# A change to a kernel

A Trainium2 kernel in Tile for eight cores. Each change is traced through the code before it is run; then its result is given, and at the end why.

## The inputs

From the reference program:

~~~python
kernel_name = 'mk_seq_postln_d1_jaxref_r4_73cf97'
~~~

The reference program's inputs, by name, type and shape, before any split over the cores:

~~~text
L0_attn_hidden_states: bfloat16 [2, 1024, 512]
L0_attn_Wq: bfloat16 [512, 2048]
L0_attn_Wk: bfloat16 [512, 2048]
L0_attn_Wv: bfloat16 [512, 2048]
L0_attn_Wo: bfloat16 [2048, 512]
L0_ffn_w_router: bfloat16 [512]
L0_ffn_wq: bfloat16 [512, 2048]
L0_ffn_bq: bfloat16 [2048]
L0_ffn_wk: bfloat16 [512, 1024]
L0_ffn_bk: bfloat16 [1024]
L0_ffn_wv: bfloat16 [512, 1024]
L0_ffn_bv: bfloat16 [1024]
L0_ffn_wo: bfloat16 [2048, 512]
L0_ffn_w_gate: bfloat16 [512, 2048]
L0_ffn_w_up: bfloat16 [512, 2048]
L0_ffn_w_down: bfloat16 [2048, 512]
L0_ffn_ln1_w: bfloat16 [512]
L0_ffn_ln2_w: bfloat16 [512]
~~~

## The kernel

This version passes the check below.

~~~python
import numpy as np
import concourse.bass as bass
from concourse import mybir
BF = mybir.dt.bfloat16
F16 = mybir.dt.float16
F32 = mybir.dt.float32
U32 = mybir.dt.uint32
ACT = mybir.ActivationFunctionType
ALU = mybir.AluOpType
AX = mybir.AxisListType
ALL = ("core_a", "core_b", "hbm")
def input_shard_spec():
    return {
        "L0_attn_Wq": (None, ALL),
        "L0_attn_Wk": (None, ALL),
        "L0_attn_Wv": (None, ALL),
        "L0_ffn_wq": (None, ALL),
        "L0_ffn_bq": (ALL,),
        "L0_ffn_wk": (None, ALL),
        "L0_ffn_bk": (ALL,),
        "L0_ffn_wv": (None, ALL),
        "L0_ffn_bv": (ALL,),
    }
def _tables():
    pos = np.arange(1024, dtype=np.float32)
    inv = (1.0 / 10000.0 ** (np.arange(0, 128, 2, dtype=np.float32) / np.float32(128))).astype(np.float32)
    ang = (pos[:, None] * inv[None, :]).astype(np.float32)
    cs = np.concatenate([np.cos(ang)] * 2 + [np.sin(ang)] * 2, axis=1).reshape(8, 128, 256)
    tok = (np.arange(8)[:, None, None] * 128 + np.arange(128)[None, :, None] + np.array([0, 1024])[None, None, :])
    j = (np.arange(8)[None, :] * 128 + np.arange(128)[:, None])
    thr = np.zeros((8, 128, 8, 128), np.float32)
    for r in range(8):
        i = r * 128 + np.arange(128)
        thr[r] = np.where(j[:, :, None] < i[None, None, :], 1e-37, 0.0)
    return cs.astype(np.float16), tok.astype(np.float16), thr
def kernel(tc, ins, outs):
    import ml_dtypes
    nc = tc.nc
    out = outs[0]
    x = ins["L0_attn_hidden_states"]
    G8 = [list(range(8))]
    SC = 128.0 ** -0.5
    cs_np, tok_np, thr_np = _tables()
    cs_d = nc.inline_tensor(cs_np, name="cs_table")
    tok_d = nc.inline_tensor(tok_np, name="tok_table")
    thr_d = nc.inline_tensor(thr_np.astype(ml_dtypes.bfloat16), name="thr_table")
    eye = np.eye(128, dtype=np.float32)
    eyeb_d = nc.inline_tensor(eye.astype(ml_dtypes.bfloat16), name="eye_bf")
    eyeh_d = nc.inline_tensor(eye.astype(np.float16), name="eye_h")
    eyef_d = nc.inline_tensor(eye, name="eye_f")
    iota_d = nc.inline_tensor(np.broadcast_to(np.arange(128, dtype=np.float32), (128, 128)).copy(), name="iota_f")
    corner = np.zeros((128, 2, 64), np.float32)
    corner[64:, 0, :] = -1e30
    corner[:64, 1, :] = -1e30
    corner_d = nc.inline_tensor(corner.astype(ml_dtypes.bfloat16), name="corner")
    selm = np.zeros((128, 2, 128), np.float16)
    selm[0, 0, :] = 1.0
    selm[1:3, 1, :] = 1.0
    selm_d = nc.inline_tensor(selm, name="selm")
    nc.scalar.preload_act_table_set("natural_log_exp_and_others")
    with tc.sbuf_pool(name="w", bufs=1) as wp, tc.psum_pool(name="ps", bufs=2) as pp:
        pid = nc.sync.partition_id()
        def load(shape, dt, name, src, eng=None):
            t = wp.tile(shape, dt, name=name)
            (eng or nc.sync).dma_start(out=t[:], in_=src)
            return t
        eyeb = load([128, 128], BF, "eyeb", eyeb_d[:, :], nc.scalar)
        xx = wp.tile([128, 8192], BF, name="xx", tag="big")
        x0 = xx[:, 0:4096].rearrange("p (t d) -> p t d", d=512)
        xT0 = xx[:, 4096:8192].rearrange("p (k t) -> p k t", t=1024)
        x0v = x[0, :, :].rearrange("(t p) d -> p t d", p=128)
        nc.sync.dma_start(out=x0[:, 0:2, :], in_=x0v[:, 0:2, :])
        wqkv = [wp.tile([128, 4, 256], BF, name=f"w{nm}_sb") for nm in "qkv"]
        def loadw(i, eng):
            nm = ("L0_attn_Wq", "L0_attn_Wk", "L0_attn_Wv")[i]
            eng.dma_start(out=wqkv[i][:], in_=ins[nm].rearrange("(k p) n -> p k n", p=128))
        loadw(0, nc.scalar)
        loadw(1, nc.scalar)
        nc.sync.dma_start(out=x0[:, 2:4, :], in_=x0v[:, 2:4, :])
        nc.sync.dma_start(out=x0[:, 4:6, :], in_=x0v[:, 4:6, :])
        nc.sync.dma_start(out=x0[:, 6:8, :], in_=x0v[:, 6:8, :])
        loadw(2, nc.scalar)
        cornerb = load([128, 2, 64], BF, "cornerb", corner_d[:, :, :])
        eyeh = load([128, 128], F16, "eyeh", eyeh_d[:, :])
        xr = load([128, 2, 512], BF, "xr", x[:, bass.ds(pid * 128, 128), :].rearrange("b p d -> p b d"))
        cst = load([128, 256], F16, "cst", cs_d[bass.ds(pid, 1), :, :].rearrange("a p d -> (a p) d"))
        tok = load([128, 2], F16, "tok", tok_d[bass.ds(pid, 1), :, :].rearrange("a p d -> (a p) d"))
        wo_sb = wp.tile([128, 16, 512], BF, name="wo_sb")
        thr = load([128, 8, 128], BF, "thr", thr_d[bass.ds(pid, 1), :, :, :].rearrange("a p r d -> (a p) r d"))
        eyef = load([128, 128], F32, "eyef", eyef_d[:, :])
        iota = load([128, 128], F32, "iota", iota_d[:, :])
        selt = load([128, 2, 128], F16, "selt", selm_d[:, :, :])
        wr = load([128, 512], BF, "wr", ins["L0_ffn_w_router"][:].partition_broadcast(128))
        ln_bf = wp.tile([128, 2, 4], BF, name="ln_bf")
        nc.sync.dma_start(out=ln_bf[:, 0, :], in_=ins["L0_ffn_ln1_w"].rearrange("(k p) -> p k", p=128))
        nc.sync.dma_start(out=ln_bf[:, 1, :], in_=ins["L0_ffn_ln2_w"].rearrange("(k p) -> p k", p=128))
        fin_w = wp.tile([128, 4, 512], BF, name="fin_w", tag="t4")
        nc.sync.dma_start(out=fin_w[:, :, 0:256], in_=ins["L0_ffn_wq"].rearrange("(k p) n -> p k n", p=128))
        nc.sync.dma_start(out=fin_w[:, :, 256:384], in_=ins["L0_ffn_wk"].rearrange("(k p) n -> p k n", p=128))
        nc.sync.dma_start(out=fin_w[:, :, 384:512], in_=ins["L0_ffn_wv"].rearrange("(k p) n -> p k n", p=128))
        bias_r = wp.tile([1, 384], BF, name="bias_r")
        nc.sync.dma_start(out=bias_r[:, 0:256], in_=ins["L0_ffn_bq"][:].unsqueeze(0))
        nc.sync.dma_start(out=bias_r[:, 256:384], in_=ins["L0_ffn_bk"][:].unsqueeze(0))
        bv_bf = wp.tile([128, 1], BF, name="bv_bf")
        nc.sync.dma_start(out=bv_bf[:], in_=ins["L0_ffn_bv"].rearrange("(h p) -> p h", p=128))
        fwo_sb = wp.tile([128, 16, 512], BF, name="fwo_sb")
        wg_sb = wp.tile([128, 4, 2048], BF, name="wg_sb")
        wd_sb = wp.tile([128, 16, 512], BF, name="wd_sb")
        def pieces(dst, nm, pat):
            src = ins[nm].rearrange(pat, p=128)
            n = dst.shape[1] // 4
            return [(dst[:, n * i : n * (i + 1), :], src[:, n * i : n * (i + 1), :]) for i in range(4)]
        bulk = pieces(wo_sb, "L0_attn_Wo", "(h p) n -> p h n") + pieces(fwo_sb, "L0_ffn_wo", "(h p) n -> p h n")
        bulk += pieces(wg_sb, "L0_ffn_w_gate", "(k p) n -> p k n") + pieces(wd_sb, "L0_ffn_w_down", "(h p) n -> p h n")
        def load_after(inst, n):
            for _ in range(min(n, len(bulk))):
                dst, src = bulk.pop(0)
                d = nc.sync.dma_start(out=dst, in_=src)
                tc.add_manual_dep(
                    d.ins,
                    inst.ins.name,
                    mybir.DependencyInfo(mybir.DependencyClass.Sync, mybir.DependencyReason.DATA),
                    reason="the weights leave the queues free for the exchanges",
                )
        ones_f = wp.tile([128, 128], F32, name="ones_f")
        nc.gpsimd.memset(ones_f[:], 1.0)
        ones_h = wp.tile([128, 1], F16, name="ones_h")
        nc.gpsimd.memset(ones_h[:], 1.0)
        mean_h = wp.tile([128, 128], F16, name="mean_h")
        nc.gpsimd.memset(mean_h[:], 1.0 / 512.0)
        eps5 = wp.tile([128, 1], F32, name="eps5")
        nc.gpsimd.memset(eps5[:], 1e-5)
        eps6 = wp.tile([128, 1], F32, name="eps6")
        nc.gpsimd.memset(eps6[:], 1e-6)
        ext = wp.tile([128, 2, 128], F16, name="ext")
        nc.gpsimd.memset(ext[:], 0.0)
        nc.gpsimd.tensor_copy(ext[:, :, 0], tok[:])
        ln_f = wp.tile([128, 2, 4], F32, name="ln_f")
        nc.gpsimd.tensor_copy(ln_f[:], ln_bf[:])
        bv_f = wp.tile([128, 1], F32, name="bv_f")
        nc.gpsimd.tensor_copy(bv_f[:], bv_bf[:])
        w7 = wp.tile([128, 4, 896], F16, name="w7")
        lnq = wp.tile([128, 4], F32, name="lnq")
        nc.gpsimd.tensor_scalar_mul(lnq[:], ln_f[:, 0, :], SC)
        for k in range(4):
            nc.gpsimd.tensor_scalar_mul(w7[:, k, 0:256], fin_w[:, k, 0:256], lnq[:, k : k + 1])
            nc.gpsimd.tensor_scalar_mul(w7[:, k, 256:384], fin_w[:, k, 256:384], ln_f[:, 0, k : k + 1])
            nc.gpsimd.tensor_scalar_mul(w7[:, k, 768:896], fin_w[:, k, 384:512], ln_f[:, 0, k : k + 1])
        for k in range(4):
            src = w7[:, k, 0:384].rearrange("p (i u f) -> p i u f", i=3, u=2)
            dst = w7[:, k, 384:768].rearrange("p (i u f) -> p i u f", i=3, u=2)
            nc.gpsimd.tensor_scalar_mul(dst[:, :, 0, :], src[:, :, 1, :], -1.0)
            nc.gpsimd.tensor_copy(dst[:, :, 1, :], src[:, :, 0, :])
        brow = wp.tile([128, 768], F16, name="brow")
        nc.gpsimd.memset(brow[:], 0.0)
        nc.gpsimd.tensor_scalar_mul(brow[0:1, 0:256], bias_r[:, 0:256], SC)
        nc.gpsimd.tensor_copy(brow[0:1, 256:384], bias_r[:, 256:384])
        bs = brow[0:1, 0:384].rearrange("p (i u f) -> p i u f", i=3, u=2)
        bd = brow[0:1, 384:768].rearrange("p (i u f) -> p i u f", i=3, u=2)
        nc.gpsimd.tensor_scalar_mul(bd[:, :, 0, :], bs[:, :, 1, :], -1.0)
        nc.gpsimd.tensor_copy(bd[:, :, 1, :], bs[:, :, 0, :])
        wsum = wp.tile([128, 1], F32, name="wsum")
        xT1 = wp.tile([128, 8, 4, 128], BF, name="xT1")
        rh = [[wp.tile([128, 8, 128], F16, name=f"rh{b}{h}") for h in range(2)] for b in range(2)]
        sall = [wp.tile([128, 8, 1], F32, name=f"sall{b}") for b in range(2)]
        rx = [wp.tile([128, 8, 112], F16, name=f"rx{b}") for b in range(2)]
        hall = [wp.tile([128, 8, 112], F16, name=f"hall{b}") for b in range(2)]
        ra = wp.tile([128, 2, 8, 32], F16, name="ra")
        tall = [wp.tile([128, 8, 512], BF, name=f"tall{b}") for b in range(2)]
        fin_all = wp.tile([128, 2, 512], BF, name="fin_all")
        idx_all = wp.tile([128, 2], F32, name="idx_all")
        def ps(tag, shape, dt=F32):
            return pp.tile(shape, dt, name=f"ps_{tag}", tag=tag)
        shared = [xT1[:], fin_all[:], idx_all[:], ra[:]]
        for b in range(2):
            shared += [rh[b][0][:], rh[b][1][:], sall[b][:], rx[b][:], hall[b][:], tall[b][:]]
        with tc.collective(replica_groups=G8, shared_outs=shared, sems=17) as cc:
            sems = list(cc.sems)
            def allgather(dst, src, pat="R p f -> S p R f", **kw):
                s = sems.pop()
                n = cc.remote_dma_broadcast_einops(dst, src, remote_sem=s, repeat=pat, **kw)
                cc.wait_inc(s, n, acquire=[dst])
            def alltoall(dst, src):
                s = sems.pop()
                n = cc.remote_dma_broadcast_einops(dst, src, remote_sem=s, rearrange="R p S f -> S p R f")
                cc.wait_inc(s, n, acquire=[dst])
            def xpose(t):
                pt = ps("A" if t % 2 else "B", [128, 4, 128], BF)
                for k in range(4):
                    nc.tensor.transpose(pt[:, k, :], x0[:, t, k * 128 : (k + 1) * 128], eyeb[:])
                if t % 2:
                    nc.scalar.activation(xT0[:, :, t * 128 : (t + 1) * 128], pt[:], ACT.Copy)
                else:
                    nc.vector.tensor_copy(xT0[:, :, t * 128 : (t + 1) * 128], pt[:])
            QT = [[wp.tile([128, 1024], F16, name=f"QT{b}{h}", tag=f"QT{h}") for h in range(2)] for b in range(2)]
            KT = [[wp.tile([128, 1024], F16, name=f"KT{b}{h}", tag=f"KT{h}") for h in range(2)] for b in range(2)]
            V = [wp.tile([128, 8, 256], F16, name=f"V{b}") for b in range(2)]
            def xcols(b, k, t0, t1):
                if b == 0:
                    return xT0[:, k, t0 * 128 : t1 * 128]
                return xT1[:, t0:t1, k, :] if t1 - t0 > 1 else xT1[:, t0, k, :]
            def proj(dst, w_sb, b, h, scale, c):
                pq = ps("A", [128, 512])
                for k in range(4):
                    nc.tensor.matmul(pq[:], w_sb[:, k, h * 128 : (h + 1) * 128], xcols(b, k, 4 * c, 4 * c + 4), start=(k == 0), stop=(k == 3))
                nc.scalar.activation(dst[:, c * 512 : (c + 1) * 512], pq[:], ACT.Copy, scale=scale)
            def projV(b, t2):
                pv = ps("A", [128, 2, 256])
                for u in range(2):
                    for k in range(4):
                        t = 2 * t2 + u
                        nc.tensor.matmul(pv[:, u, :], xcols(b, k, t, t + 1), wqkv[2][:, k, :], start=(k == 0), stop=(k == 3))
                nc.scalar.activation(V[b][:, 2 * t2 : 2 * t2 + 2, :], pv[:], ACT.Copy)
            def attn_pair(b, h, i0, av):
                tp = ps("T", [128, 2, 384], F16)
                rng = []
                for i in (i0, i0 + 1):
                    lo, hi = max(0, i - 1), min(7, i + 1)
                    n = hi - lo + 1
                    off = lo - (i - 1)
                    rng.append((i, lo, n, off))
                    s = ps("S", [128, 384])
                    a, e = off * 128, (off + n) * 128
                    nc.tensor.matmul(s[:, a:e], QT[b][h][:, i * 128 : (i + 1) * 128], KT[b][h][:, lo * 128 : (hi + 1) * 128], start=True, stop=False)
                    if n == 3:
                        sv = s[:].rearrange("p (a f) -> p a f", f=64)[:, 0:6:5, :]
                        nc.tensor.matmul(sv, eyeb[:], cornerb[:], start=False, stop=True)
                    elif i == 0:
                        nc.tensor.matmul(s[:, 320:384], eyeb[:], cornerb[:, 1, :], start=False, stop=True)
                    else:
                        nc.tensor.matmul(s[:, 0:64], eyeb[:], cornerb[:, 0, :], start=False, stop=True)
                    nmx = wp.tile([128, 1], F32, name="nmx", bufs=4)
                    nc.vector.tensor_reduce(nmx[:], s[:, a:e], axis=AX.X, op=ALU.max, negate=True)
                    p = wp.tile([128, 384], F16, name="p", bufs=4)
                    sm = wp.tile([128, 1], F32, name="sm", bufs=4)
                    nc.scalar.activation(p[:, a:e], s[:, a:e], ACT.Exp, bias=nmx[:], accum_out=sm[:])
                    rs = wp.tile([128, 1], F32, name="rs", bufs=4)
                    nc.vector.reciprocal(rs[:], sm[:])
                    nc.vector.tensor_scalar_mul(p[:, a:e], p[:, a:e], rs[:])
                    for c in range(n):
                        c0 = (off + c) * 128
                        nc.tensor.transpose(tp[:, i - i0, c0 : c0 + 128], p[:, c0 : c0 + 128], eyeh[:])
                pT = wp.tile([128, 768], F16, name="pT", bufs=3)
                a = rng[0][3] * 128
                e = 384 + (rng[1][3] + rng[1][2]) * 128
                tpf = tp[:].rearrange("p u f -> p (u f)")
                if (i0 // 2) % 2 == 0:
                    nc.vector.tensor_copy(pT[:, a:e], tpf[:, a:e])
                else:
                    nc.scalar.activation(pT[:, a:e], tpf[:, a:e], ACT.Copy)
                for i, lo, n, off in rng:
                    for c in range(n):
                        c0 = (i - i0) * 384 + (off + c) * 128
                        last = nc.tensor.matmul(av[:, (i % 4) * 128 : (i % 4 + 1) * 128], V[b][:, lo + c, h * 128 : (h + 1) * 128], pT[:, c0 : c0 + 128], start=(c == 0), stop=(c == n - 1))
                return last
            def attn_head(b, h, after):
                aT = wp.tile([128, 8, 128], F16, name="aT", bufs=2)
                for half in range(2):
                    av = ps("B", [128, 512])
                    for q in range(2):
                        last = attn_pair(b, h, 4 * half + 2 * q, av)
                        for fn in after[2 * half + q]:
                            fn(last) if fn is L1 or fn is L2 else fn()
                    nc.vector.tensor_copy(aT[:, 4 * half : 4 * half + 4, :], av[:].rearrange("p (a f) -> p a f", f=128))
                alltoall(rh[b][h][:], aT[:])
            def L1(last):
                load_after(last, 1)
            def L2(last):
                load_after(last, 2)
            def Q(b, h, c):
                return lambda: proj(QT[b][h], wqkv[0], b, h, SC, c)
            def K(b, h, c):
                return lambda: proj(KT[b][h], wqkv[1], b, h, 1.0, c)
            def Vp(b, t2):
                return lambda: projV(b, t2)
            z = [wp.tile([128, 512], F16, name=f"z{b}") for b in range(2)]
            cr = [wp.tile([128, 1], F32, name=f"cr{b}") for b in range(2)]
            to = [wp.tile([128, 512], BF, name=f"to{b}") for b in range(2)]
            sc = [wp.tile([128, 1], F32, name=f"sc{b}") for b in range(2)]
            xsT = wp.tile([128, 4, 2, 16], F32, name="xsT")
            hown = wp.tile([128, 2, 112], F16, name="hown")
            qk1 = [wp.tile([128, 3, 128], F16, name=f"qk1{b}") for b in range(2)]
            qk2 = [wp.tile([128, 3, 128], F16, name=f"qk2{b}") for b in range(2)]
            ks0 = wp.tile([128, 128], F16, name="ks0")
            fv = [wp.tile([128, 128], F16, name=f"fv{b}") for b in range(2)]
            Y = [None, None]
            def wo_part(b, h):
                if h == 0:
                    Y[b] = ps("A", [128, 512])
                    nc.tensor.matmul(Y[b][:], eyeb[:], xr[:, b, :], start=True, stop=False)
                for g in range(8):
                    nc.tensor.matmul(Y[b][:], rh[b][h][:, g, :], wo_sb[:, 2 * g + h, :], start=False, stop=(h == 1 and g == 7))
            def score(b):
                y = Y[b]
                st = wp.tile([128, 6], F32, name="st")
                mv = wp.tile([128, 2], F32, name="mv")
                yw = wp.tile([128, 1], F32, name="yw")
                junk = wp.tile([128, 512], BF, name="junk")
                nc.vector.bn_stats(st[:], y[:])
                nc.vector.bn_aggr(mv[:], st[:])
                rstd = wp.tile([128, 1], F32, name="rstd")
                nc.scalar.activation(rstd[:], mv[:, 1:2], ACT.Ln, bias=eps5[:])
                nc.scalar.activation(rstd[:], rstd[:], ACT.Exp, scale=-0.5)
                nc.vector.scalar_tensor_tensor(junk[:], y[:], 1.0, wr[:], ALU.mult, ALU.mult, accum_out=yw[:])
                t0 = wp.tile([128, 1], F32, name="t0")
                nc.vector.tensor_scalar(t0[:], mv[:, 0:1], wsum[:], yw[:], ALU.mult, ALU.subtract)
                nc.vector.scalar_tensor_tensor(sc[b][:], t0[:], -1.0, rstd[:], ALU.mult, ALU.mult)
                allgather(sall[b][:], sc[b][:])
                nmr = wp.tile([128, 1], F32, name="nmr")
                nc.vector.scalar_tensor_tensor(nmr[:], mv[:, 0:1], -1.0, rstd[:], ALU.mult, ALU.mult)
                nc.scalar.activation(z[b][:], y[:], ACT.Identity, bias=nmr[:], scale=rstd[:])
                nc.vector.tensor_copy(ext[:, b, 1:2], sc[b][:])
                nc.vector.tensor_sub(ext[:, b, 2:3], sc[b][:], ext[:, b, 1:2])
                nc.vector.tensor_scalar(cr[b][:], mv[:, 1:2], rstd[:], rstd[:], ALU.mult, ALU.mult)
                nc.scalar.activation(cr[b][:], cr[b][:], ACT.Ln, bias=eps5[:], scale=4.0)
                nc.scalar.activation(cr[b][:], cr[b][:], ACT.Exp, scale=-0.5)
            def plain_rows(b):
                nc.vector.tensor_scalar(to[b][:], z[b][:], cr[b][:], 2.0, ALU.mult, ALU.mult)
                allgather(tall[b][:], to[b][:])
                nc.sync.dma_start(out=out[b, :, :].rearrange("(r p) f -> p r f", p=128), in_=tall[b][:])
            def select(b):
                dg = wp.tile([128, 128], F32, name="dg")
                nc.vector.tensor_scalar_mul(dg[:], eyef[:], sc[b][:])
                srow = ps("B", [128, 128])
                nc.tensor.matmul(srow[:], ones_f[:], dg[:], start=True, stop=True)
                srs = wp.tile([128, 128], F32, name="srs")
                nc.scalar.activation(srs[:], srow[:], ACT.Copy)
                t4 = wp.tile([128, 2048], F16, name="t4", tag="t4")
                gm = t4[:, 0:1024].rearrange("p (r i) -> p r i", i=128)
                gx = t4[:, 1024:1920].rearrange("p (s k c) -> p s k c", s=8, k=7)
                rk = ps("B", [128, 1])
                for r in range(8):
                    nc.vector.scalar_tensor_tensor(gm[:, r, :], srs[:], sall[b][:, r, :], thr[:, r, :], ALU.subtract, ALU.is_lt)
                for r in range(8):
                    nc.tensor.matmul(rk[:], gm[:, r, :], ones_h[:], start=(r == 0), stop=(r == 7))
                rks = wp.tile([128, 1], F32, name="rks")
                nc.vector.tensor_copy(rks[:], rk[:])
                sel = wp.tile([128, 128], F16, name="sel")
                nc.vector.tensor_scalar(sel[:], iota[:], rks[:], None, ALU.is_equal)
                for k0, k1 in ((0, 4), (4, 7)):
                    g = ps("S", [128, 4, 128])
                    for k in range(k0, k1):
                        if k < 4:
                            lhs = z[b][:, k * 128 : (k + 1) * 128]
                        elif k < 6:
                            lhs = cst[:, (k - 4) * 128 : (k - 3) * 128]
                        else:
                            lhs = ext[:, b, :]
                        nc.tensor.matmul(g[:, k - k0, :], lhs, sel[:], start=True, stop=True)
                    gv = g[:, 0 : k1 - k0, :].rearrange("p k (s c) -> p s k c", c=16)
                    if k0 == 0:
                        nc.vector.tensor_copy(gx[:, :, k0:k1, :], gv)
                    else:
                        nc.scalar.activation(gx[:, :, k0:k1, :], gv, ACT.Copy)
                alltoall(rx[b][:], gx.rearrange("p s k c -> p s (k c)"))
            def own_slots(b):
                xs = ps("B", [128, 112])
                for r in range(8):
                    nc.tensor.matmul(xs[:], eyeh[:], rx[b][:, r, :], start=(r == 0), stop=(r == 7))
                nc.vector.tensor_copy(hown[:, b, :], xs[:])
                allgather(hall[b][:], hown[:, b, :])
                nc.scalar.activation(xsT[:, :, b, :], xs[:, 0:64].rearrange("p (k c) -> p k c", c=16), ACT.Copy)
            def slot_attention(b):
                H = hall[b]
                nk = 128 * (b + 1)
                sq = wp.tile([128, 4, 128], F16, name="sq")
                Hk = H[:, :, 0:64].rearrange("p r (k c) -> p k r c", c=16)
                nc.vector.tensor_mul(sq[:].rearrange("p k (r c) -> p k r c", c=16), Hk, Hk)
                hT = wp.tile([128, 4, 128], F16, name="hT")
                eT = wp.tile([128, 128], F16, name="eT")
                nc.vector.tensor_copy(eT[:].rearrange("p (r c) -> p r c", c=16), H[:, :, 96:112])
                nc.vector.tensor_copy(hT[:].rearrange("p k (r c) -> p k r c", c=16), Hk)
                pq = [ps("A", [128, 3, 128]) for _ in range(2)]
                for u in range(2):
                    for i in range(3):
                        col = (3 * u + i) * 128
                        for k in range(4):
                            nc.tensor.matmul(pq[u][:, i, :], w7[:, k, col : col + 128], H[:, :, k * 16 : (k + 1) * 16], start=(i == 0 and k == 0), stop=False)
                ms = ps("B", [128, 129])
                for k in range(4):
                    nc.tensor.matmul(ms[:, 0:128], mean_h[:], sq[:, k, :], start=(k == 0), stop=(k == 3))
                for k in range(4):
                    nc.tensor.matmul(ms[:, 128:129], sq[:, k, :], mean_h[:, 0:1], start=(k == 0), stop=(k == 3))
                lnm = wp.tile([128, 129], F32, name="lnm")
                nc.scalar.activation(lnm[:], ms[:], ACT.Ln, bias=eps6[:])
                inv = wp.tile([128, 128], F16, name="inv")
                nc.scalar.activation(inv[:], lnm[:, 0:128], ACT.Exp, scale=0.5)
                rr = wp.tile([128, 129], F32, name="rr")
                nc.scalar.activation(rr[:], lnm[:], ACT.Exp, scale=-0.5)
                csr = wp.tile([128, 2, 128], F32, name="csr")
                nc.vector.tensor_tensor(
                    csr[:].rearrange("p j (r c) -> p j r c", c=16),
                    H[:, :, 64:96].rearrange("p r (j c) -> p j r c", c=16),
                    rr[:, 0:128].rearrange("p (r c) -> p r c", c=16).unsqueeze(1).broadcast_to([128, 2, 8, 16]),
                    ALU.mult,
                )
                for u in range(2):
                    for i in range(3):
                        col = (3 * u + i) * 128
                        nc.tensor.matmul(pq[u][:, i, :], brow[:, col : col + 128], inv[:], start=False, stop=(i == 2))
                nc.vector.tensor_mul(qk1[b][:], pq[0][:], csr[:, 0:1, :].broadcast_to([128, 3, 128]))
                nc.vector.tensor_mul(qk2[b][:], pq[1][:], csr[:, 1:2, :].broadcast_to([128, 3, 128]))
                if b == 0:
                    nc.vector.tensor_add(ks0[:], qk1[0][:, 2, :], qk2[0][:, 2, :])
                pv = ps("B", [128, 128])
                for k in range(4):
                    nc.tensor.matmul(pv[:], hT[:, k, :], w7[:, k, 768:896], start=(k == 0), stop=(k == 3))
                nc.scalar.activation(fv[b][:], pv[:], ACT.Copy, scale=rr[:, 128:129])
                ok = ps("T", [128, 129])
                nc.tensor.matmul(ok[:, 0:128], selt[:, 0, :], eT[:], start=True, stop=True)
                nc.tensor.matmul(ok[:, 128:129], eT[:], eyeh[:, 0:1], start=True, stop=True)
                okc = wp.tile([128, 1], F32, name="okc")
                nc.vector.tensor_copy(okc[:], ok[:, 128:129])
                mk = wp.tile([128, 128], BF, name="mk")
                nc.vector.tensor_scalar(mk[:], ok[:, 0:128], okc[:], -1e30, ALU.is_gt, ALU.mult)
                ga = wp.tile([128, 8, 2, 16], F16, name="ga")
                av = ps("B", [128, 2, 128])
                for h in range(2):
                    s = ps("S", [128, 256])
                    qs = (qk1[b][:, h, :], qk2[b][:, h, :])
                    if b == 1:
                        for u in range(2):
                            nc.tensor.matmul(s[:, 0:128], qs[u], ks0[:], start=(u == 0), stop=(u == 1))
                    o = b * 128
                    nc.tensor.matmul(s[:, o : o + 128], eyeb[:], mk[:], start=True, stop=False)
                    for u in range(2):
                        for w, kk in enumerate((qk1[b], qk2[b])):
                            nc.tensor.matmul(s[:, o : o + 128], qs[u], kk[:, 2, :], start=False, stop=(u == 1 and w == 1))
                    nmx = wp.tile([128, 1], F32, name="fnmx", bufs=4)
                    nc.vector.tensor_reduce(nmx[:], s[:, 0:nk], axis=AX.X, op=ALU.max, negate=True)
                    p = wp.tile([128, 256], F16, name="fp", bufs=4)
                    sm = wp.tile([128, 1], F32, name="fsm", bufs=4)
                    nc.scalar.activation(p[:, 0:nk], s[:, 0:nk], ACT.Exp, bias=nmx[:], accum_out=sm[:])
                    rs = wp.tile([128, 1], F32, name="frs", bufs=4)
                    nc.vector.reciprocal(rs[:], sm[:])
                    nc.vector.tensor_scalar_mul(p[:, 0:nk], p[:, 0:nk], rs[:])
                    tp = ps("T", [128, 256], F16)
                    for c in range(b + 1):
                        nc.tensor.transpose(tp[:, c * 128 : (c + 1) * 128], p[:, c * 128 : (c + 1) * 128], eyeh[:])
                    pT = wp.tile([128, 256], F16, name="fpT", bufs=4)
                    if h == 0:
                        nc.vector.tensor_copy(pT[:, 0:nk], tp[:, 0:nk])
                    else:
                        nc.scalar.activation(pT[:, 0:nk], tp[:, 0:nk], ACT.Copy)
                    for c in range(b + 1):
                        nc.tensor.matmul(av[:, h, :], fv[c][:], pT[:, c * 128 : (c + 1) * 128], start=(c == 0), stop=(c == b))
                    avv = av[:, h, :].rearrange("p (s c) -> p s c", c=16)
                    if h == 0:
                        nc.vector.tensor_scalar_add(ga[:, :, h, :], avv, bv_f[:])
                    else:
                        nc.scalar.activation(ga[:, :, h, :], avv, ACT.Identity, bias=bv_f[:])
                alltoall(ra[:, b], ga[:].rearrange("p s h c -> p s (h c)"))
            for t in range(4):
                xpose(t)
            for fn in (Q(0, 0, 0), K(0, 0, 0), Vp(0, 0), Vp(0, 1)):
                fn()
            for t in range(4, 8):
                xpose(t)
            pt = ps("T", [128, 4, 128], BF)
            for k in range(4):
                nc.tensor.transpose(pt[:, k, :], xr[:, 1, k * 128 : (k + 1) * 128], eyeb[:])
            xT1o = wp.tile([128, 512], BF, name="xT1o")
            ev = nc.vector.tensor_copy(xT1o[:], pt[:].rearrange("p k t -> p (k t)"))
            allgather(xT1[:].rearrange("p r k t -> p r (k t)"), xT1o[:])
            load_after(ev, 2)
            attn_head(0, 0, [
                [L1, Q(0, 0, 1), K(0, 0, 1), Vp(0, 2)],
                [L1, Vp(0, 3), Q(0, 1, 0)],
                [L2, K(0, 1, 0), Q(0, 1, 1)],
                [L2, K(0, 1, 1)],
            ])
            wu_t = wp.tile([128, 8192], BF, name="wu_t", tag="big")
            wu_sb = wu_t[:].rearrange("p (k n) -> p k n", k=4)
            bulk.extend(pieces(wu_sb, "L0_ffn_w_up", "(k p) n -> p k n"))
            attn_head(0, 1, [
                [L1, Q(1, 0, 0), K(1, 0, 0)],
                [L2, Vp(1, 0), Vp(1, 1)],
                [L1, Q(1, 0, 1), K(1, 0, 1)],
                [L2, Vp(1, 2), Vp(1, 3)],
            ])
            nc.vector.reduce_sum(wsum[:], wr[:], axis=AX.X)
            attn_head(1, 0, [
                [L2, Q(1, 1, 0), K(1, 1, 0)],
                [L2, lambda: wo_part(0, 0)],
                [L2, Q(1, 1, 1), lambda: wo_part(0, 1), lambda: score(0)],
                [L2, K(1, 1, 1)],
            ])
            attn_head(1, 1, [
                [lambda: select(0)],
                [lambda: own_slots(0)],
                [lambda: plain_rows(0)],
                [lambda: slot_attention(0)],
            ])
            wo_part(1, 0)
            wo_part(1, 1)
            score(1)
            select(1)
            own_slots(1)
            ix = ps("T", [16, 2])
            for b in range(2):
                nc.tensor.matmul(ix[:, b : b + 1], hown[:, b, 96:112], eyeh[:, 0:1], start=True, stop=True)
            ixs = wp.tile([16, 2], F32, name="ixs")
            nc.vector.tensor_copy(ixs[:], ix[:])
            slot_attention(1)
            plain_rows(1)
            gs = ps("T", [128, 2, 16])
            nc.tensor.matmul(gs[:], selt[:, 1, :], hown[:, :, 96:112], start=True, stop=True)
            gt = wp.tile([128, 32], F32, name="gt")
            nc.scalar.activation(gt[:], gs[:].rearrange("p b c -> p (b c)"), ACT.Exp, scale=-1.0)
            nc.vector.tensor_scalar_add(gt[:], gt[:], 1.0)
            nc.vector.reciprocal(gt[:], gt[:])
            xg = wp.tile([128, 4, 32], F16, name="xg")
            xsf = xsT[:].rearrange("p k b c -> p k (b c)")
            nc.vector.tensor_add(xg[:], xsf, xsf)
            allgather(idx_all[:], ixs[:], "R p f -> S (R p) f")
            idx_u = wp.tile([128, 2], U32, name="idx_u")
            nc.vector.tensor_copy(idx_u[:], idx_all[:])
            xo = ps("B", [128, 4, 2, 16])
            for k in range(4):
                for hh in range(16):
                    nc.tensor.matmul(xo[:, k], fwo_sb[:, hh, k * 128 : (k + 1) * 128], ra[:, :, hh // 2, (hh % 2) * 16 : (hh % 2 + 1) * 16], start=(hh == 0), stop=(hh == 15))
            xof = xo[:].rearrange("p k b c -> p k (b c)")
            x1 = wp.tile([128, 4, 32], F32, name="x1")
            nc.vector.tensor_add(x1[:], xof, xsf)
            h2 = wp.tile([128, 4, 32], F16, name="h2")
            nc.vector.tensor_mul(h2[:], x1[:], ln_f[:, 1, :].unsqueeze(2).broadcast_to([128, 4, 32]))
            sq2 = wp.tile([128, 4, 32], F16, name="sq2")
            nc.scalar.activation(sq2[:], x1[:], ACT.Square)
            ms2 = ps("T", [128, 32])
            for k in range(4):
                nc.tensor.matmul(ms2[:], mean_h[:], sq2[:, k, :], start=(k == 0), stop=(k == 3))
            rr2 = wp.tile([128, 32], F32, name="rr2")
            nc.scalar.activation(rr2[:], ms2[:], ACT.Ln, bias=eps6[:])
            nc.scalar.activation(rr2[:], rr2[:], ACT.Exp, scale=-0.5)
            rb = rr2[:].unsqueeze(1).broadcast_to([128, 4, 32])
            hm = wp.tile([128, 16, 32], F16, name="hm")
            for q in range(4):
                pg = ps("A", [128, 4, 32])
                pu = ps("S", [128, 4, 32])
                for c in range(4):
                    col = (4 * q + c) * 128
                    for k in range(4):
                        nc.tensor.matmul(pg[:, c, :], wg_sb[:, k, col : col + 128], h2[:, k, :], start=(k == 0), stop=(k == 3))
                    for k in range(4):
                        nc.tensor.matmul(pu[:, c, :], wu_sb[:, k, col : col + 128], h2[:, k, :], start=(k == 0), stop=(k == 3))
                gr = wp.tile([128, 4, 32], F32, name="gr")
                nc.vector.tensor_mul(gr[:], pg[:], rb)
                sg = wp.tile([128, 4, 32], F32, name="sg")
                nc.scalar.activation(sg[:], gr[:], ACT.Silu)
                ur = wp.tile([128, 4, 32], F32, name="ur")
                nc.vector.tensor_mul(ur[:], pu[:], rb)
                nc.vector.tensor_mul(hm[:, 4 * q : 4 * q + 4, :], sg[:], ur[:])
            dn = ps("B", [128, 4, 32])
            for k in range(4):
                for c in range(16):
                    nc.tensor.matmul(dn[:, k, :], wd_sb[:, c, k * 128 : (k + 1) * 128], hm[:, c, :], start=(c == 0), stop=(c == 15))
            nc.scalar.preload_act_table_set("natural_log_exp_and_others")
            gb = gt[:].unsqueeze(1).broadcast_to([128, 4, 32])
            x1m = wp.tile([128, 4, 32], F32, name="x1m")
            nc.vector.tensor_sub(x1m[:], x1[:], xsf)
            f0 = wp.tile([128, 4, 32], F32, name="f0")
            nc.vector.tensor_add(f0[:], x1m[:], dn[:])
            fT = wp.tile([128, 4, 32], F16, name="fT")
            nc.vector.tensor_mul(fT[:], f0[:], gb)
            fp = ps("T", [32, 512])
            for k in range(4):
                nc.tensor.matmul(fp[:, k * 128 : (k + 1) * 128], xg[:, k, :], eyeh[:], start=True, stop=False)
                nc.tensor.matmul(fp[:, k * 128 : (k + 1) * 128], fT[:, k, :], eyeh[:], start=False, stop=True)
            fst = wp.tile([32, 6], F32, name="fst")
            fmv = wp.tile([32, 2], F32, name="fmv")
            nc.vector.bn_stats(fst[:], fp[:])
            nc.vector.bn_aggr(fmv[:], fst[:])
            frs = wp.tile([32, 1], F32, name="frstd")
            nc.scalar.activation(frs[:], fmv[:, 1:2], ACT.Ln, bias=eps5[0:32, :])
            nc.scalar.activation(frs[:], frs[:], ACT.Exp, scale=-0.5)
            fob = wp.tile([32, 512], BF, name="fob")
            nc.vector.tensor_scalar(fob[:], fp[:], fmv[:, 0:1], frs[:], ALU.subtract, ALU.mult)
            allgather(fin_all[:], fob[:], "R (b p) f -> S (R p) b f", sizes={"b": 2, "p": 16})
            of = out[:, :, :].rearrange("b t f -> (b t) f")
            for b in range(2):
                nc.gpsimd.indirect_dma_start(out=of, out_offset=bass.IndirectOffsetOnAxis(ap=idx_u[:, b : b + 1], axis=0), in_=fin_all[:, b, :], in_offset=None)
~~~

## The check

Each version is built for the chip and then run in the instruction-level simulator with its race detector on. The run must end, and the outputs must be finite and agree with the reference within bounds. A version can fail by a data race, a semaphore race, a deadlock, NaN or inf, wrong values, a read of memory that it has not written, or a refusal by the build. The simulator fills memory that was never written with NaN and refuses most reads of bytes that still belong to an earlier tile. Tile gives a tile its slot at its first write; tiles of one tag take their slots in the order in which the code first writes them, while other ready work may be reordered; a deadlock over slots is found when the kernel is built.

## Change 1, to the kernel above

~~~diff
--- before.py
+++ after.py
@@ -122,6 +122,14 @@
                     mybir.DependencyInfo(mybir.DependencyClass.Sync, mybir.DependencyReason.DATA),
                     reason="the weights leave the queues free for the exchanges",
                 )
+        def behind(inst, prev):
+            if prev is not None:
+                tc.add_manual_dep(
+                    inst.ins,
+                    prev.ins.name,
+                    mybir.DependencyInfo(mybir.DependencyClass.NoSync, mybir.DependencyReason.DATA),
+                    reason="issue order",
+                )
         ones_f = wp.tile([128, 128], F32, name="ones_f")
         nc.gpsimd.memset(ones_f[:], 1.0)
         ones_h = wp.tile([128, 1], F16, name="ones_h")
@@ -199,29 +207,37 @@
                 if b == 0:
                     return xT0[:, k, t0 * 128 : t1 * 128]
                 return xT1[:, t0:t1, k, :] if t1 - t0 > 1 else xT1[:, t0, k, :]
-            def proj(dst, w_sb, b, h, scale, c):
+            def proj(dst, w_sb, b, h, scale, c, gate=None):
                 pq = ps("A", [128, 512])
                 for k in range(4):
-                    nc.tensor.matmul(pq[:], w_sb[:, k, h * 128 : (h + 1) * 128], xcols(b, k, 4 * c, 4 * c + 4), start=(k == 0), stop=(k == 3))
+                    m = nc.tensor.matmul(pq[:], w_sb[:, k, h * 128 : (h + 1) * 128], xcols(b, k, 4 * c, 4 * c + 4), start=(k == 0), stop=(k == 3))
+                    if k == 0:
+                        behind(m, gate)
                 nc.scalar.activation(dst[:, c * 512 : (c + 1) * 512], pq[:], ACT.Copy, scale=scale)
-            def projV(b, t2):
+            def projV(b, t2, gate=None):
                 pv = ps("A", [128, 2, 256])
                 for u in range(2):
                     for k in range(4):
                         t = 2 * t2 + u
-                        nc.tensor.matmul(pv[:, u, :], xcols(b, k, t, t + 1), wqkv[2][:, k, :], start=(k == 0), stop=(k == 3))
+                        m = nc.tensor.matmul(pv[:, u, :], xcols(b, k, t, t + 1), wqkv[2][:, k, :], start=(k == 0), stop=(k == 3))
+                        if u == 0 and k == 0:
+                            behind(m, gate)
                 nc.scalar.activation(V[b][:, 2 * t2 : 2 * t2 + 2, :], pv[:], ACT.Copy)
-            def attn_pair(b, h, i0, av):
-                tp = ps("T", [128, 2, 384], F16)
-                rng = []
+            class Pair:
+                pass
+            def front(b, h, i0):
+                o = Pair()
+                o.b, o.h, o.i0, o.rng, o.p = b, h, i0, [], []
                 for i in (i0, i0 + 1):
                     lo, hi = max(0, i - 1), min(7, i + 1)
                     n = hi - lo + 1
                     off = lo - (i - 1)
-                    rng.append((i, lo, n, off))
+                    o.rng.append((i, lo, n, off))
                     s = ps("S", [128, 384])
                     a, e = off * 128, (off + n) * 128
-                    nc.tensor.matmul(s[:, a:e], QT[b][h][:, i * 128 : (i + 1) * 128], KT[b][h][:, lo * 128 : (hi + 1) * 128], start=True, stop=False)
+                    m = nc.tensor.matmul(s[:, a:e], QT[b][h][:, i * 128 : (i + 1) * 128], KT[b][h][:, lo * 128 : (hi + 1) * 128], start=True, stop=False)
+                    if i == i0:
+                        o.first = m
                     if n == 3:
                         sv = s[:].rearrange("p (a f) -> p a f", f=64)[:, 0:6:5, :]
                         nc.tensor.matmul(sv, eyeb[:], cornerb[:], start=False, stop=True)
@@ -230,49 +246,40 @@
                     else:
                         nc.tensor.matmul(s[:, 0:64], eyeb[:], cornerb[:, 0, :], start=False, stop=True)
                     nmx = wp.tile([128, 1], F32, name="nmx", bufs=4)
-                    nc.vector.tensor_reduce(nmx[:], s[:, a:e], axis=AX.X, op=ALU.max, negate=True)
+                    o.max = nc.vector.tensor_reduce(nmx[:], s[:, a:e], axis=AX.X, op=ALU.max, negate=True)
                     p = wp.tile([128, 384], F16, name="p", bufs=4)
                     sm = wp.tile([128, 1], F32, name="sm", bufs=4)
                     nc.scalar.activation(p[:, a:e], s[:, a:e], ACT.Exp, bias=nmx[:], accum_out=sm[:])
                     rs = wp.tile([128, 1], F32, name="rs", bufs=4)
                     nc.vector.reciprocal(rs[:], sm[:])
                     nc.vector.tensor_scalar_mul(p[:, a:e], p[:, a:e], rs[:])
+                    o.p.append(p)
+                return o
+            def back(o, av):
+                b, h, i0 = o.b, o.h, o.i0
+                tp = ps("T", [128, 2, 384], F16)
+                for (i, lo, n, off), p in zip(o.rng, o.p):
                     for c in range(n):
                         c0 = (off + c) * 128
                         nc.tensor.transpose(tp[:, i - i0, c0 : c0 + 128], p[:, c0 : c0 + 128], eyeh[:])
                 pT = wp.tile([128, 768], F16, name="pT", bufs=3)
-                a = rng[0][3] * 128
-                e = 384 + (rng[1][3] + rng[1][2]) * 128
+                a = o.rng[0][3] * 128
+                e = 384 + (o.rng[1][3] + o.rng[1][2]) * 128
                 tpf = tp[:].rearrange("p u f -> p (u f)")
                 if (i0 // 2) % 2 == 0:
                     nc.vector.tensor_copy(pT[:, a:e], tpf[:, a:e])
                 else:
                     nc.scalar.activation(pT[:, a:e], tpf[:, a:e], ACT.Copy)
-                for i, lo, n, off in rng:
+                for i, lo, n, off in o.rng:
                     for c in range(n):
                         c0 = (i - i0) * 384 + (off + c) * 128
-                        last = nc.tensor.matmul(av[:, (i % 4) * 128 : (i % 4 + 1) * 128], V[b][:, lo + c, h * 128 : (h + 1) * 128], pT[:, c0 : c0 + 128], start=(c == 0), stop=(c == n - 1))
-                return last
-            def attn_head(b, h, after):
-                aT = wp.tile([128, 8, 128], F16, name="aT", bufs=2)
-                for half in range(2):
-                    av = ps("B", [128, 512])
-                    for q in range(2):
-                        last = attn_pair(b, h, 4 * half + 2 * q, av)
-                        for fn in after[2 * half + q]:
-                            fn(last) if fn is L1 or fn is L2 else fn()
-                    nc.vector.tensor_copy(aT[:, 4 * half : 4 * half + 4, :], av[:].rearrange("p (a f) -> p a f", f=128))
-                alltoall(rh[b][h][:], aT[:])
-            def L1(last):
-                load_after(last, 1)
-            def L2(last):
-                load_after(last, 2)
+                        o.last = nc.tensor.matmul(av[:, (i % 4) * 128 : (i % 4 + 1) * 128], V[b][:, lo + c, h * 128 : (h + 1) * 128], pT[:, c0 : c0 + 128], start=(c == 0), stop=(c == n - 1))
             def Q(b, h, c):
-                return lambda: proj(QT[b][h], wqkv[0], b, h, SC, c)
+                return lambda o: proj(QT[b][h], wqkv[0], b, h, SC, c, o and o.first)
             def K(b, h, c):
-                return lambda: proj(KT[b][h], wqkv[1], b, h, 1.0, c)
+                return lambda o: proj(KT[b][h], wqkv[1], b, h, 1.0, c, o and o.first)
             def Vp(b, t2):
-                return lambda: projV(b, t2)
+                return lambda o: projV(b, t2, o and o.first)
             z = [wp.tile([128, 512], F16, name=f"z{b}") for b in range(2)]
             cr = [wp.tile([128, 1], F32, name=f"cr{b}") for b in range(2)]
             to = [wp.tile([128, 512], BF, name=f"to{b}") for b in range(2)]
@@ -284,12 +291,15 @@
             ks0 = wp.tile([128, 128], F16, name="ks0")
             fv = [wp.tile([128, 128], F16, name=f"fv{b}") for b in range(2)]
             Y = [None, None]
-            def wo_part(b, h):
+            def wo_part(b, h, gate=None):
                 if h == 0:
                     Y[b] = ps("A", [128, 512])
                     nc.tensor.matmul(Y[b][:], eyeb[:], xr[:, b, :], start=True, stop=False)
                 for g in range(8):
-                    nc.tensor.matmul(Y[b][:], rh[b][h][:, g, :], wo_sb[:, 2 * g + h, :], start=False, stop=(h == 1 and g == 7))
+                    m = nc.tensor.matmul(Y[b][:], rh[b][h][:, g, :], wo_sb[:, 2 * g + h, :], start=False, stop=(h == 1 and g == 7))
+                    if g == 0:
+                        behind(m, gate)
+                return m
             def score(b):
                 y = Y[b]
                 st = wp.tile([128, 6], F32, name="st")
@@ -318,11 +328,12 @@
                 nc.vector.tensor_scalar(to[b][:], z[b][:], cr[b][:], 2.0, ALU.mult, ALU.mult)
                 allgather(tall[b][:], to[b][:])
                 nc.sync.dma_start(out=out[b, :, :].rearrange("(r p) f -> p r f", p=128), in_=tall[b][:])
-            def select(b):
+            def select(b, gate_pe=None, gate_dve=None):
                 dg = wp.tile([128, 128], F32, name="dg")
                 nc.vector.tensor_scalar_mul(dg[:], eyef[:], sc[b][:])
                 srow = ps("B", [128, 128])
-                nc.tensor.matmul(srow[:], ones_f[:], dg[:], start=True, stop=True)
+                m = nc.tensor.matmul(srow[:], ones_f[:], dg[:], start=True, stop=True)
+                behind(m, gate_pe)
                 srs = wp.tile([128, 128], F32, name="srs")
                 nc.scalar.activation(srs[:], srow[:], ACT.Copy)
                 t4 = wp.tile([128, 2048], F16, name="t4", tag="t4")
@@ -330,7 +341,9 @@
                 gx = t4[:, 1024:1920].rearrange("p (s k c) -> p s k c", s=8, k=7)
                 rk = ps("B", [128, 1])
                 for r in range(8):
-                    nc.vector.scalar_tensor_tensor(gm[:, r, :], srs[:], sall[b][:, r, :], thr[:, r, :], ALU.subtract, ALU.is_lt)
+                    m = nc.vector.scalar_tensor_tensor(gm[:, r, :], srs[:], sall[b][:, r, :], thr[:, r, :], ALU.subtract, ALU.is_lt)
+                    if r == 0:
+                        behind(m, gate_dve)
                 for r in range(8):
                     nc.tensor.matmul(rk[:], gm[:, r, :], ones_h[:], start=(r == 0), stop=(r == 7))
                 rks = wp.tile([128, 1], F32, name="rks")
@@ -353,19 +366,22 @@
                     else:
                         nc.scalar.activation(gx[:, :, k0:k1, :], gv, ACT.Copy)
                 alltoall(rx[b][:], gx.rearrange("p s k c -> p s (k c)"))
-            def own_slots(b):
+            def own_slots(b, gate=None):
                 xs = ps("B", [128, 112])
                 for r in range(8):
-                    nc.tensor.matmul(xs[:], eyeh[:], rx[b][:, r, :], start=(r == 0), stop=(r == 7))
+                    m = nc.tensor.matmul(xs[:], eyeh[:], rx[b][:, r, :], start=(r == 0), stop=(r == 7))
+                    if r == 0:
+                        behind(m, gate)
                 nc.vector.tensor_copy(hown[:, b, :], xs[:])
                 allgather(hall[b][:], hown[:, b, :])
                 nc.scalar.activation(xsT[:, :, b, :], xs[:, 0:64].rearrange("p (k c) -> p k c", c=16), ACT.Copy)
-            def slot_attention(b):
+            def slot_attention(b, gate_pe=None, gate_dve=None):
                 H = hall[b]
                 nk = 128 * (b + 1)
                 sq = wp.tile([128, 4, 128], F16, name="sq")
                 Hk = H[:, :, 0:64].rearrange("p r (k c) -> p k r c", c=16)
-                nc.vector.tensor_mul(sq[:].rearrange("p k (r c) -> p k r c", c=16), Hk, Hk)
+                m = nc.vector.tensor_mul(sq[:].rearrange("p k (r c) -> p k r c", c=16), Hk, Hk)
+                behind(m, gate_dve)
                 hT = wp.tile([128, 4, 128], F16, name="hT")
                 eT = wp.tile([128, 128], F16, name="eT")
                 nc.vector.tensor_copy(eT[:].rearrange("p (r c) -> p r c", c=16), H[:, :, 96:112])
@@ -375,7 +391,9 @@
                     for i in range(3):
                         col = (3 * u + i) * 128
                         for k in range(4):
-                            nc.tensor.matmul(pq[u][:, i, :], w7[:, k, col : col + 128], H[:, :, k * 16 : (k + 1) * 16], start=(i == 0 and k == 0), stop=False)
+                            m = nc.tensor.matmul(pq[u][:, i, :], w7[:, k, col : col + 128], H[:, :, k * 16 : (k + 1) * 16], start=(i == 0 and k == 0), stop=False)
+                            if u == 0 and i == 0 and k == 0:
+                                behind(m, gate_pe)
                 ms = ps("B", [128, 129])
                 for k in range(4):
                     nc.tensor.matmul(ms[:, 0:128], mean_h[:], sq[:, k, :], start=(k == 0), stop=(k == 3))
@@ -453,7 +471,7 @@
             for t in range(4):
                 xpose(t)
             for fn in (Q(0, 0, 0), K(0, 0, 0), Vp(0, 0), Vp(0, 1)):
-                fn()
+                fn(None)
             for t in range(4, 8):
                 xpose(t)
             pt = ps("T", [128, 4, 128], BF)
@@ -463,37 +481,57 @@
             ev = nc.vector.tensor_copy(xT1o[:], pt[:].rearrange("p k t -> p (k t)"))
             allgather(xT1[:].rearrange("p r k t -> p r (k t)"), xT1o[:])
             load_after(ev, 2)
-            attn_head(0, 0, [
-                [L1, Q(0, 0, 1), K(0, 0, 1), Vp(0, 2)],
-                [L1, Vp(0, 3), Q(0, 1, 0)],
-                [L2, K(0, 1, 0), Q(0, 1, 1)],
-                [L2, K(0, 1, 1)],
-            ])
-            wu_t = wp.tile([128, 8192], BF, name="wu_t", tag="big")
-            wu_sb = wu_t[:].rearrange("p (k n) -> p k n", k=4)
-            bulk.extend(pieces(wu_sb, "L0_ffn_w_up", "(k p) n -> p k n"))
-            attn_head(0, 1, [
-                [L1, Q(1, 0, 0), K(1, 0, 0)],
-                [L2, Vp(1, 0), Vp(1, 1)],
-                [L1, Q(1, 0, 1), K(1, 0, 1)],
-                [L2, Vp(1, 2), Vp(1, 3)],
-            ])
-            nc.vector.reduce_sum(wsum[:], wr[:], axis=AX.X)
-            attn_head(1, 0, [
-                [L2, Q(1, 1, 0), K(1, 1, 0)],
-                [L2, lambda: wo_part(0, 0)],
-                [L2, Q(1, 1, 1), lambda: wo_part(0, 1), lambda: score(0)],
-                [L2, K(1, 1, 1)],
-            ])
-            attn_head(1, 1, [
-                [lambda: select(0)],
-                [lambda: own_slots(0)],
-                [lambda: plain_rows(0)],
-                [lambda: slot_attention(0)],
-            ])
-            wo_part(1, 0)
-            wo_part(1, 1)
+            slots = [(b, h, i0) for b in range(2) for h in range(2) for i0 in (0, 2, 4, 6)]
+            fill = [
+                [Q(0, 0, 1), K(0, 0, 1), Vp(0, 2)],
+                [Vp(0, 3), Q(0, 1, 0)],
+                [K(0, 1, 0)],
+                [K(0, 1, 1)],
+                [Q(0, 1, 1), Q(1, 0, 0)],
+                [K(1, 0, 0), Vp(1, 0)],
+                [Vp(1, 1)],
+                [K(1, 0, 1)],
+                [Q(1, 0, 1), Vp(1, 2)],
+                [Vp(1, 3), Q(1, 1, 0)],
+                [K(1, 1, 0), lambda o: wo_part(0, 0, o.first), lambda o: wo_part(0, 1, o.first), lambda o: score(0)],
+                [K(1, 1, 1)],
+                [Q(1, 1, 1), lambda o: select(0, o.first, o.max)],
+                [],
+                [lambda o: wo_part(1, 0, o.first), lambda o: own_slots(0, o.first)],
+                [],
+            ]
+            nload = [2, 2, 2, 2, 2, 2, 1, 0, 2, 2, 1, 0, 0, 0, 0, 0]
+            nxt = front(*slots[0])
+            for n, (b, h, i0) in enumerate(slots):
+                cur = nxt
+                if i0 == 0:
+                    aT = wp.tile([128, 8, 128], F16, name="aT", bufs=2)
+                if i0 % 4 == 0:
+                    av = ps("B", [128, 512])
+                if n == 0:
+                    for fn in fill[0]:
+                        fn(cur)
+                if n < 15:
+                    nxt = front(*slots[n + 1])
+                back(cur, av)
+                if n > 0:
+                    for fn in fill[n]:
+                        fn(cur)
+                if n == 4:
+                    wu_t = wp.tile([128, 8192], BF, name="wu_t", tag="big")
+                    wu_sb = wu_t[:].rearrange("p (k n) -> p k n", k=4)
+                    bulk.extend(pieces(wu_sb, "L0_ffn_w_up", "(k p) n -> p k n"))
+                    nc.vector.reduce_sum(wsum[:], wr[:], axis=AX.X)
+                load_after(cur.last, nload[n])
+                if i0 % 4 == 2:
+                    q4 = (i0 // 4) * 4
+                    nc.vector.tensor_copy(aT[:, q4 : q4 + 4, :], av[:].rearrange("p (a f) -> p a f", f=128))
+                if i0 == 6:
+                    alltoall(rh[b][h][:], aT[:])
+            assert not bulk
+            wo_last = wo_part(1, 1)
             score(1)
+            slot_attention(0, wo_last)
             select(1)
             own_slots(1)
             ix = ps("T", [16, 2])
@@ -502,6 +540,7 @@
             ixs = wp.tile([16, 2], F32, name="ixs")
             nc.vector.tensor_copy(ixs[:], ix[:])
             slot_attention(1)
+            plain_rows(0)
             plain_rows(1)
             gs = ps("T", [128, 2, 16])
             nc.tensor.matmul(gs[:], selt[:, 1, :], hown[:, :, 96:112], start=True, stop=True)
~~~

### Trace

1. Hunks in order.
 - `behind` is new: a NoSync edge from one instruction to an earlier one.
 - `proj` and `projV` gain a gate on their first matmul (tag A).
 - `attn_pair` splits into `front` (tag S; `nmx`, `p`, `sm`, `rs`) and `back` (tag T; `pT`, `av` on tag B). `attn_head`, `L1` and `L2` go.
 - `Q`, `K`, `Vp` take a Pair or None.
 - `wo_part`, `select`, `own_slots` and `slot_attention` gain gates; `wo_part` returns its last matmul.
 - The four `attn_head` calls become a loop of 16 slots with `fill` and `nload`; `wu_t` is created at n = 4 and `reduce_sum` into `wsum` moves there.
 - The tail becomes `wo_part(1, 1)`, `score(1)`, `slot_attention(0, wo_last)`, `select(1)`, and so on; `plain_rows(0)` moves after `slot_attention(1)`.

2. Are the edges pointed the right way? `load_after` passes `d.ins, inst.ins.name` to make the load follow `inst`; `behind` passes `inst.ins, prev.ins.name`, the same order. Gate engines: `o.first` is a PE matmul and gates matmuls; `o.max` is a `nc.vector.tensor_reduce` and gates a `nc.vector.scalar_tensor_tensor`; `wo_last` is a matmul and gates the first `pq[0]` matmul. Each edge joins two instructions of one engine, so NoSync suffices. Each target is traced before its source: `cur` comes from `front` called one trip earlier, or before the loop. No edge points forward. `fn(None)` gives `o and o.first` = None, and `behind` skips it.

3. Who has written what when `front(k)` is traced? For k of 2 or more, `front(k)` runs in trip k-1 before `fill[k-1]`, so it sees fills up to k-2. `front(1)` sees `fill[0]` because of `if n == 0`.
 - `front(0)`: i = 0, 1, keys to column 384; chunk 0 of Q and K was made before the loop.
 - `front(1)`: i = 3 needs key block 4, columns 512 to 640; `K(0,0,1)` is in `fill[0]`.
 - `front(2)`, `front(3)`: Q chunk 1, also `fill[0]`.
 - `front(4)` = (0,1,0): `Q(0,1,0)` in fill 1, `K(0,1,0)` in fill 2, limit 2. Exactly met.
 - `front(5)`: `K(0,1,1)` in fill 3, limit 3. Met.
 - `front(6)`: `Q(0,1,1)` in fill 4, limit 4. Met.
 - `front(8)`: `Q(1,0,0)` fill 4, `K(1,0,0)` fill 5, limit 6.
 - `front(9)`: `K(1,0,1)` fill 7, limit 7. `front(10)`: `Q(1,0,1)` fill 8, limit 8.
 - `front(12)`: `Q(1,1,0)` fill 9, `K(1,1,0)` fill 10, limit 10.
 - `front(13)`: `K(1,1,1)` fill 11, limit 11. `front(14)`: `Q(1,1,1)` fill 12, limit 12.
 No read precedes its write.

4. V for `back(k)`, limit fill k-1. `back(0)`: blocks 0 to 2, from `Vp(0,0)` and `Vp(0,1)`. `back(1)`: block 4 from `Vp(0,2)`, fill 0. `back(2)`: block 6 from `Vp(0,3)`, fill 1. `back(8)`: blocks 0 to 2 from fills 5 and 6. `back(9)`: block 4 from fill 8. `back(10)`: block 6 from fill 9. All are in time.

5. QT and KT share one slot per h. QT[1][0] is first written in fill 4; QT[0][0]'s last reader is `front(3)`, traced in trip 2. KT[1][0]: fill 5 against the same. QT[1][1] in fill 9 and KT[1][1] in fill 10 come after `front(7)` of trip 6. So no tile is overwritten ahead of a reader still to come in the code, and no slot cycle arises here.

6. Tag "big": `xx` against `wu_t`. Batch-0 projections read xT0; the last is `Q(0,1,1)` in fill 4, traced before the `wu_t` block of trip 4. Load count: 16 pieces at first; `ev` takes 2; trips 0 to 4 take 10, which is 12 by the end of trip 4. The append of 4 comes just before trip 4's pop, when 10 are gone. The `nload` sum is 18, plus 2 is 20 = 16 + 4, and `assert not bulk` holds. The first `wu_t` piece is number 17, popped in trip 8. `wo_sb`'s four pieces are popped by trip 0, ahead of `wo_part` in trip 10.

7. Slots held longer by the pipelining. `p` has 4 buffers: two of `front(n)` and two of `front(n+1)`; `back(n)` is traced before `front(n+2)`, so four suffice. `nmx`, `sm`, `rs` are consumed inside `front`. S: each `s` is freed by its Exp, before the third is written. T: one `tp` per `back`, freed by the `pT` copy.

8. Tag B, two slots. Trip 12: `av` first written in `back(12)`, then `srow` in the other slot, read into `srs`, then `rk` after that release. `av` is copied out in trip 13. Trip 14: the new `av`, then `xs`, with `rk` free by then. Program order is a schedule that never needs three.

9. Tag A, with Y long-lived. Y[0] opens in fill 10 and is read out by `score(0)` in the same fill. Y[1] opens in fill 14, and fill 15 is empty; then come `wo_part(1, 1)` and `score(1)`. Only afterwards does `slot_attention(0)` want two A tiles for `pq`. Could this deadlock? Had `slot_attention(0)` stood between the two `wo_part`s, Y[1] would have held one of the two slots; as printed `score(1)` is first, and its last read of `y` depends on nothing later. This closes. Y[1]'s accumulation stays open across other matmuls, but in its own bank; the Trainium skill's PSUM page limits a first matmul's clear to its own 2 KiB bank, so other groups leave it intact.

10. Exchanges. Calls: xT1 1, rh 4, sall 2, rx 2, hall 2, tall 2, ra 2, idx 1, fin 1, total 17 against `sems=17`. `sems.pop()` runs in trace order, identical on each core, so each exchange keeps its own semaphore. Reads after waits: rh[0][1] is sent in trip 7 and used in trip 10; `sall[0]` trip 10, used trip 12; `rx[0]` trip 12, used trip 14; `rh[1][0]` trip 11, used trip 14; `hall[0]` trip 14, used after the loop; rh[1][1] trip 15, used next. A core waits only on sends that precede the wait in the common code, so no cross-core cycle appears. Which engine carries `wait_inc` is not printed.

11. Output halves: `q4` is 0 for i0 = 2 and 4 for i0 = 6; `av` is renewed at i0 = 0 and 4; `aT` at i0 = 0; all eight blocks are filled before `alltoall`. Transposes cover the same `tp` columns as before, so `pT[:, a:e]` reads only written ones: i0 = 0 starts at 128, i0 = 6 ends at 640.

12. Moved tail. `plain_rows(0)` needs `z[0]`, `cr[0]`, `to[0]`, each with its own name per batch, so `score(1)` does not overwrite them. Its write to `out` is still traced before the indirect DMA, so the row overwrite keeps its order. `ks0` and `fv[0]` come from `slot_attention(0)`, still before `slot_attention(1)`. `select(1)` between them uses B, S and `t4`; `t4`'s earlier tile ends with the `rx[0]` send. `wsum` is written in trip 4, ahead of trip 10.

13. Names: `m` and `o` are local in each function, and `o = b * 128` in `slot_attention` shadows nothing it needs. The loop's `b`, `h`, `n` are not captured by a lambda that reads them late, since `Q`, `K`, `Vp` bind them as arguments. No SBUF tile was added or enlarged.

14. No fault was found. The riskiest new accesses are the fronts running one pair ahead with zero slack, such as `front(14)` reading `Q(1,1,1)`; `[Q(1,1,1), lambda o: select(0, o.first, o.max)]` in `fill[12]` closes that one. The riskiest held slot is Y[1], closed by `score(1)` preceding `slot_attention(0, wo_last)`. The forecast is a pass; the remaining doubt lies in the scheduler's treatment of the added edges.

Verdict before the run: it passes the check (chance of passing: 88 in 100).

### Result

The version passed the check.

## Why change 1 passed

A near version read memory that it had not written, or went out of bounds:

~~~text
concourse.bass_interp.WorkerFailure: Worker process crashed during simulation: 1 (exit code 1), 2 (exit code 1), 3 (exit code 1), 4 (exit code 1), 5 (exit code 1), 6 (exit code 1), 7 (exit code 1), 8 (exit code 1)
Worker 1 raised RuntimeError: Attempt to read data for sbuf tensor KT01_223 (id: 62) accessed memory that's partially uninitialized
(The other workers' errors are in this exception's `raised`, and on stderr.)
~~~

From that version to this one:

~~~diff
--- before.py
+++ after.py
@@ -487,17 +487,17 @@
                 [Vp(0, 3), Q(0, 1, 0)],
                 [K(0, 1, 0)],
-                [Q(0, 1, 1)],
-                [K(0, 1, 1), Q(1, 0, 0)],
+                [K(0, 1, 1)],
+                [Q(0, 1, 1), Q(1, 0, 0)],
                 [K(1, 0, 0), Vp(1, 0)],
                 [Vp(1, 1)],
-                [Q(1, 0, 1)],
-                [K(1, 0, 1), Vp(1, 2)],
+                [K(1, 0, 1)],
+                [Q(1, 0, 1), Vp(1, 2)],
                 [Vp(1, 3), Q(1, 1, 0)],
-                [K(1, 1, 0), lambda o: wo_part(0, 0, o.first)],
-                [lambda o: wo_part(0, 1, o.first), lambda o: score(0)],
-                [Q(1, 1, 1), K(1, 1, 1)],
-                [lambda o: select(0, o.first, o.max)],
-                [lambda o: wo_part(1, 0, o.first)],
-                [lambda o: own_slots(0, o.first)],
+                [K(1, 1, 0), lambda o: wo_part(0, 0, o.first), lambda o: wo_part(0, 1, o.first), lambda o: score(0)],
+                [K(1, 1, 1)],
+                [Q(1, 1, 1), lambda o: select(0, o.first, o.max)],
+                [],
+                [lambda o: wo_part(1, 0, o.first), lambda o: own_slots(0, o.first)],
+                [],
             ]
             nload = [2, 2, 2, 2, 2, 2, 1, 0, 2, 2, 1, 0, 0, 0, 0, 0]
~~~

The place where it could break is each `front`, which reads Q and K one pair ahead of `back`. `nxt = front(*slots[n + 1])` is traced in trip n before `fill[n]`, so for n above 0 it sees only fills up to n-1.

`front(5)` is slot (0, 1, 2). Its i = 3 has lo = 2 and hi = 4, so it reads `KT[0][1]` columns 256 to 640. `K(0, 1, 0)` writes 0 to 512 and `K(0, 1, 1)` writes 512 to 1024. `front(5)` runs in trip 4 and may use fills up to 3. The passing list has `[K(0, 1, 1)],` as fill 3, exactly in time.

The near version put `[Q(0, 1, 1)],` there and `[K(0, 1, 1), Q(1, 0, 0)],` at fill 4, after `front(5)`. Columns 512 to 640 were then unwritten. The message says so: `KT01_223` is "partially uninitialized".

The same edit moved `K(1, 0, 1)` from fill 8 to 7 for `front(9)`, and `K(1, 1, 1)` from 12 to 11 for `front(13)`; those two late placements were not reached by any run. Swapping Q later is safe: `front(6)` is the first to need `Q(0, 1, 1)`, and fill 4 is its limit.

The rule comes from the code's order, with the message confirming it.

The trace in hindsight. The forecast was right. Step 3 decided it: "`front(5)`: `K(0,1,1)` in fill 3, limit 3. Met." is the very margin that the near version lost. Recounted, the V limits, the 20 loads and the 17 exchanges also hold.

Step 10 left open which engine carries `wait_inc`; by default it executes nothing and holds no engine, and later accesses to the `acquire` buffer on this core wait. The pass settles, for the simulator, the closing doubt about the scheduler and the added edges, and the slot questions of steps 8 and 9. It settles nothing about the chip.

To carry over. When a loop is pipelined so that a stage runs one trip ahead of its filler work, compute for each early read the last filler traced before it. Include the neighbour block: here the second row of the pair at `i0 = 2` needs keys from the next chunk while its own queries still lie in the first.
